# DLRM tower in raw Bass: one-hot lookup for small tables, indirect gather for large ones, a three-part bf16 Gram matrix and an fp32 MLP

A Trainium2 kernel in raw Bass, reviewed for correctness before it was run.

## The reference

~~~python
import numpy as np
import jax
import jax.numpy as jnp
def _softmax(x, axis=-1):
    return jax.nn.softmax(x, axis=axis)
def _gelu(x):
    return jax.nn.gelu(x, approximate=True)
def _silu(x):
    return jax.nn.silu(x)
def _sigmoid(x):
    return jax.nn.sigmoid(x)
def _layernorm(x, axis=-1, eps=1e-05):
    m = jnp.mean(x, axis=axis, keepdims=True)
    v = jnp.var(x, axis=axis, keepdims=True)
    return (x - m) / jnp.sqrt(v + eps)
def _scatter_add(tgt, idx, src, axis=0):
    return tgt.at[idx].add(src)
def _segment_sum(src, seg, n):
    return jax.ops.segment_sum(src, seg, n)
kernel_name = 'mk_dlrm_tower_d1_rec_r8_f8b1e9'
def setup_inputs(seed: int=0):
    np.random.seed(seed)
    _w = jnp.asarray
    def _rec_inputs():
        import jax
        import jax.numpy as jnp
        _tk = jax.random.key(seed)
        dense_ctx = jax.random.normal(jax.random.fold_in(_tk, 190), (512, 16), jnp.float32)
        ids = jnp.stack([jax.random.randint(jax.random.fold_in(_tk, 200 + f), (512,), 0, v, jnp.int32) for f, v in enumerate([1250, 1000, 125000, 125000, 1250, 1000, 1250, 1000, 125000, 1000, 12500, 1250, 125000, 125000, 12500, 1000, 125000, 1000, 12500, 125000, 1000, 1250, 125000, 1250, 1250, 125000, 1000, 12500, 1250, 12500, 125000, 1000, 12500, 12500, 12500, 1000, 125000, 125000, 125000, 12500, 1250, 12500, 1250, 1250, 12500, 1250, 1250, 1250, 1000, 1000])], axis=1)
        tbl_0 = 0.05 * jax.random.normal(jax.random.fold_in(_tk, 500 + 0), (1250, 16), jnp.float32)
        tbl_1 = 0.05 * jax.random.normal(jax.random.fold_in(_tk, 500 + 1), (1000, 16), jnp.float32)
        tbl_2 = 0.05 * jax.random.normal(jax.random.fold_in(_tk, 500 + 2), (125000, 16), jnp.float32)
        tbl_3 = 0.05 * jax.random.normal(jax.random.fold_in(_tk, 500 + 3), (125000, 16), jnp.float32)
        tbl_4 = 0.05 * jax.random.normal(jax.random.fold_in(_tk, 500 + 4), (1250, 16), jnp.float32)
        tbl_5 = 0.05 * jax.random.normal(jax.random.fold_in(_tk, 500 + 5), (1000, 16), jnp.float32)
        tbl_6 = 0.05 * jax.random.normal(jax.random.fold_in(_tk, 500 + 6), (1250, 16), jnp.float32)
        tbl_7 = 0.05 * jax.random.normal(jax.random.fold_in(_tk, 500 + 7), (1000, 16), jnp.float32)
        tbl_8 = 0.05 * jax.random.normal(jax.random.fold_in(_tk, 500 + 8), (125000, 16), jnp.float32)
        tbl_9 = 0.05 * jax.random.normal(jax.random.fold_in(_tk, 500 + 9), (1000, 16), jnp.float32)
        tbl_10 = 0.05 * jax.random.normal(jax.random.fold_in(_tk, 500 + 10), (12500, 16), jnp.float32)
        tbl_11 = 0.05 * jax.random.normal(jax.random.fold_in(_tk, 500 + 11), (1250, 16), jnp.float32)
        tbl_12 = 0.05 * jax.random.normal(jax.random.fold_in(_tk, 500 + 12), (125000, 16), jnp.float32)
        tbl_13 = 0.05 * jax.random.normal(jax.random.fold_in(_tk, 500 + 13), (125000, 16), jnp.float32)
        tbl_14 = 0.05 * jax.random.normal(jax.random.fold_in(_tk, 500 + 14), (12500, 16), jnp.float32)
        tbl_15 = 0.05 * jax.random.normal(jax.random.fold_in(_tk, 500 + 15), (1000, 16), jnp.float32)
        tbl_16 = 0.05 * jax.random.normal(jax.random.fold_in(_tk, 500 + 16), (125000, 16), jnp.float32)
        tbl_17 = 0.05 * jax.random.normal(jax.random.fold_in(_tk, 500 + 17), (1000, 16), jnp.float32)
        tbl_18 = 0.05 * jax.random.normal(jax.random.fold_in(_tk, 500 + 18), (12500, 16), jnp.float32)
        tbl_19 = 0.05 * jax.random.normal(jax.random.fold_in(_tk, 500 + 19), (125000, 16), jnp.float32)
        tbl_20 = 0.05 * jax.random.normal(jax.random.fold_in(_tk, 500 + 20), (1000, 16), jnp.float32)
        tbl_21 = 0.05 * jax.random.normal(jax.random.fold_in(_tk, 500 + 21), (1250, 16), jnp.float32)
        tbl_22 = 0.05 * jax.random.normal(jax.random.fold_in(_tk, 500 + 22), (125000, 16), jnp.float32)
        tbl_23 = 0.05 * jax.random.normal(jax.random.fold_in(_tk, 500 + 23), (1250, 16), jnp.float32)
        tbl_24 = 0.05 * jax.random.normal(jax.random.fold_in(_tk, 500 + 24), (1250, 16), jnp.float32)
        tbl_25 = 0.05 * jax.random.normal(jax.random.fold_in(_tk, 500 + 25), (125000, 16), jnp.float32)
        tbl_26 = 0.05 * jax.random.normal(jax.random.fold_in(_tk, 500 + 26), (1000, 16), jnp.float32)
        tbl_27 = 0.05 * jax.random.normal(jax.random.fold_in(_tk, 500 + 27), (12500, 16), jnp.float32)
        tbl_28 = 0.05 * jax.random.normal(jax.random.fold_in(_tk, 500 + 28), (1250, 16), jnp.float32)
        tbl_29 = 0.05 * jax.random.normal(jax.random.fold_in(_tk, 500 + 29), (12500, 16), jnp.float32)
        tbl_30 = 0.05 * jax.random.normal(jax.random.fold_in(_tk, 500 + 30), (125000, 16), jnp.float32)
        tbl_31 = 0.05 * jax.random.normal(jax.random.fold_in(_tk, 500 + 31), (1000, 16), jnp.float32)
        tbl_32 = 0.05 * jax.random.normal(jax.random.fold_in(_tk, 500 + 32), (12500, 16), jnp.float32)
        tbl_33 = 0.05 * jax.random.normal(jax.random.fold_in(_tk, 500 + 33), (12500, 16), jnp.float32)
        tbl_34 = 0.05 * jax.random.normal(jax.random.fold_in(_tk, 500 + 34), (12500, 16), jnp.float32)
        tbl_35 = 0.05 * jax.random.normal(jax.random.fold_in(_tk, 500 + 35), (1000, 16), jnp.float32)
        tbl_36 = 0.05 * jax.random.normal(jax.random.fold_in(_tk, 500 + 36), (125000, 16), jnp.float32)
        tbl_37 = 0.05 * jax.random.normal(jax.random.fold_in(_tk, 500 + 37), (125000, 16), jnp.float32)
        tbl_38 = 0.05 * jax.random.normal(jax.random.fold_in(_tk, 500 + 38), (125000, 16), jnp.float32)
        tbl_39 = 0.05 * jax.random.normal(jax.random.fold_in(_tk, 500 + 39), (12500, 16), jnp.float32)
        tbl_40 = 0.05 * jax.random.normal(jax.random.fold_in(_tk, 500 + 40), (1250, 16), jnp.float32)
        tbl_41 = 0.05 * jax.random.normal(jax.random.fold_in(_tk, 500 + 41), (12500, 16), jnp.float32)
        tbl_42 = 0.05 * jax.random.normal(jax.random.fold_in(_tk, 500 + 42), (1250, 16), jnp.float32)
        tbl_43 = 0.05 * jax.random.normal(jax.random.fold_in(_tk, 500 + 43), (1250, 16), jnp.float32)
        tbl_44 = 0.05 * jax.random.normal(jax.random.fold_in(_tk, 500 + 44), (12500, 16), jnp.float32)
        tbl_45 = 0.05 * jax.random.normal(jax.random.fold_in(_tk, 500 + 45), (1250, 16), jnp.float32)
        tbl_46 = 0.05 * jax.random.normal(jax.random.fold_in(_tk, 500 + 46), (1250, 16), jnp.float32)
        tbl_47 = 0.05 * jax.random.normal(jax.random.fold_in(_tk, 500 + 47), (1250, 16), jnp.float32)
        tbl_48 = 0.05 * jax.random.normal(jax.random.fold_in(_tk, 500 + 48), (1000, 16), jnp.float32)
        tbl_49 = 0.05 * jax.random.normal(jax.random.fold_in(_tk, 500 + 49), (1000, 16), jnp.float32)
        _rk = jax.random.fold_in(_tk, 7)
        W_top1 = 0.0283866 * jax.random.normal(jax.random.fold_in(_tk, 801), (1241, 512), jnp.float32)
        W_top2 = 0.0441942 * jax.random.normal(jax.random.fold_in(_tk, 802), (512, 256), jnp.float32)
        W_top3 = 0.0625 * jax.random.normal(jax.random.fold_in(_tk, 803), (256, 1), jnp.float32)
        b_top1 = jnp.zeros((512,), jnp.float32)
        b_top2 = jnp.zeros((256,), jnp.float32)
        return (dense_ctx, ids, tbl_0, tbl_1, tbl_2, tbl_3, tbl_4, tbl_5, tbl_6, tbl_7, tbl_8, tbl_9, tbl_10, tbl_11, tbl_12, tbl_13, tbl_14, tbl_15, tbl_16, tbl_17, tbl_18, tbl_19, tbl_20, tbl_21, tbl_22, tbl_23, tbl_24, tbl_25, tbl_26, tbl_27, tbl_28, tbl_29, tbl_30, tbl_31, tbl_32, tbl_33, tbl_34, tbl_35, tbl_36, tbl_37, tbl_38, tbl_39, tbl_40, tbl_41, tbl_42, tbl_43, tbl_44, tbl_45, tbl_46, tbl_47, tbl_48, tbl_49, W_top1, b_top1, W_top2, b_top2, W_top3)
    dense_ctx, ids, tbl_0, tbl_1, tbl_2, tbl_3, tbl_4, tbl_5, tbl_6, tbl_7, tbl_8, tbl_9, tbl_10, tbl_11, tbl_12, tbl_13, tbl_14, tbl_15, tbl_16, tbl_17, tbl_18, tbl_19, tbl_20, tbl_21, tbl_22, tbl_23, tbl_24, tbl_25, tbl_26, tbl_27, tbl_28, tbl_29, tbl_30, tbl_31, tbl_32, tbl_33, tbl_34, tbl_35, tbl_36, tbl_37, tbl_38, tbl_39, tbl_40, tbl_41, tbl_42, tbl_43, tbl_44, tbl_45, tbl_46, tbl_47, tbl_48, tbl_49, W_top1, b_top1, W_top2, b_top2, W_top3 = _rec_inputs()
    def _L0_rec_setup():
        import jax, jax.numpy as jnp
        import numpy as np
        _NUM_FIELDS = 50
        _I_IDX, _J_IDX = np.triu_indices(_NUM_FIELDS, k=1)
        key = jax.random.key(seed)
        x = jax.random.normal(key, (2048, _NUM_FIELDS, 16), dtype=jnp.float32)
        return {'x': x}
    _L0_rec_all = _L0_rec_setup()
    _L0_rec_in = {k: v for k, v in _L0_rec_all.items() if k in ()}
    del _L0_rec_all
    return {'dense_ctx': dense_ctx, 'ids': ids, 'tbl_0': tbl_0, 'tbl_1': tbl_1, 'tbl_2': tbl_2, 'tbl_3': tbl_3, 'tbl_4': tbl_4, 'tbl_5': tbl_5, 'tbl_6': tbl_6, 'tbl_7': tbl_7, 'tbl_8': tbl_8, 'tbl_9': tbl_9, 'tbl_10': tbl_10, 'tbl_11': tbl_11, 'tbl_12': tbl_12, 'tbl_13': tbl_13, 'tbl_14': tbl_14, 'tbl_15': tbl_15, 'tbl_16': tbl_16, 'tbl_17': tbl_17, 'tbl_18': tbl_18, 'tbl_19': tbl_19, 'tbl_20': tbl_20, 'tbl_21': tbl_21, 'tbl_22': tbl_22, 'tbl_23': tbl_23, 'tbl_24': tbl_24, 'tbl_25': tbl_25, 'tbl_26': tbl_26, 'tbl_27': tbl_27, 'tbl_28': tbl_28, 'tbl_29': tbl_29, 'tbl_30': tbl_30, 'tbl_31': tbl_31, 'tbl_32': tbl_32, 'tbl_33': tbl_33, 'tbl_34': tbl_34, 'tbl_35': tbl_35, 'tbl_36': tbl_36, 'tbl_37': tbl_37, 'tbl_38': tbl_38, 'tbl_39': tbl_39, 'tbl_40': tbl_40, 'tbl_41': tbl_41, 'tbl_42': tbl_42, 'tbl_43': tbl_43, 'tbl_44': tbl_44, 'tbl_45': tbl_45, 'tbl_46': tbl_46, 'tbl_47': tbl_47, 'tbl_48': tbl_48, 'tbl_49': tbl_49, 'W_top1': W_top1, 'b_top1': b_top1, 'W_top2': W_top2, 'b_top2': b_top2, 'W_top3': W_top3}
def reference(dense_ctx, ids, tbl_0, tbl_1, tbl_2, tbl_3, tbl_4, tbl_5, tbl_6, tbl_7, tbl_8, tbl_9, tbl_10, tbl_11, tbl_12, tbl_13, tbl_14, tbl_15, tbl_16, tbl_17, tbl_18, tbl_19, tbl_20, tbl_21, tbl_22, tbl_23, tbl_24, tbl_25, tbl_26, tbl_27, tbl_28, tbl_29, tbl_30, tbl_31, tbl_32, tbl_33, tbl_34, tbl_35, tbl_36, tbl_37, tbl_38, tbl_39, tbl_40, tbl_41, tbl_42, tbl_43, tbl_44, tbl_45, tbl_46, tbl_47, tbl_48, tbl_49, W_top1, b_top1, W_top2, b_top2, W_top3):
    import jax
    import jax.numpy as jnp
    def _L0_rec_ref(x):
        import jax, jax.numpy as jnp
        import numpy as np
        _NUM_FIELDS = 50
        _I_IDX, _J_IDX = np.triu_indices(_NUM_FIELDS, k=1)
        gram = jnp.einsum('bid,bjd->bij', x, x)
        return gram[:, _I_IDX, _J_IDX]
    e = jnp.stack([tbl_0[ids[:, 0]], tbl_1[ids[:, 1]], tbl_2[ids[:, 2]], tbl_3[ids[:, 3]], tbl_4[ids[:, 4]], tbl_5[ids[:, 5]], tbl_6[ids[:, 6]], tbl_7[ids[:, 7]], tbl_8[ids[:, 8]], tbl_9[ids[:, 9]], tbl_10[ids[:, 10]], tbl_11[ids[:, 11]], tbl_12[ids[:, 12]], tbl_13[ids[:, 13]], tbl_14[ids[:, 14]], tbl_15[ids[:, 15]], tbl_16[ids[:, 16]], tbl_17[ids[:, 17]], tbl_18[ids[:, 18]], tbl_19[ids[:, 19]], tbl_20[ids[:, 20]], tbl_21[ids[:, 21]], tbl_22[ids[:, 22]], tbl_23[ids[:, 23]], tbl_24[ids[:, 24]], tbl_25[ids[:, 25]], tbl_26[ids[:, 26]], tbl_27[ids[:, 27]], tbl_28[ids[:, 28]], tbl_29[ids[:, 29]], tbl_30[ids[:, 30]], tbl_31[ids[:, 31]], tbl_32[ids[:, 32]], tbl_33[ids[:, 33]], tbl_34[ids[:, 34]], tbl_35[ids[:, 35]], tbl_36[ids[:, 36]], tbl_37[ids[:, 37]], tbl_38[ids[:, 38]], tbl_39[ids[:, 39]], tbl_40[ids[:, 40]], tbl_41[ids[:, 41]], tbl_42[ids[:, 42]], tbl_43[ids[:, 43]], tbl_44[ids[:, 44]], tbl_45[ids[:, 45]], tbl_46[ids[:, 46]], tbl_47[ids[:, 47]], tbl_48[ids[:, 48]], tbl_49[ids[:, 49]]], axis=1)
    z = _L0_rec_ref(e)
    z = z.reshape(z.shape[0], -1)
    h = jnp.concatenate([z, dense_ctx], axis=1)
    h = jnp.maximum(h @ W_top1 + b_top1, 0.0)
    h = jnp.maximum(h @ W_top2 + b_top2, 0.0)
    y = h @ W_top3
    return y
_drawn_inputs = setup_inputs
def setup_inputs(seed=0):
    import zlib
    import numpy as np
    out = dict(_drawn_inputs(seed))
    spreads = {'b_top1': (0.0, 0.1), 'b_top2': (0.0, 0.1)}
    factors = {'tbl_0': 5.13,
     'tbl_1': 5.061,
     'tbl_2': 4.221,
     'tbl_3': 4.486,
     'tbl_4': 4.085,
     'tbl_5': 4.774,
     'tbl_6': 4.427,
     'tbl_7': 4.308,
     'tbl_8': 4.889,
     'tbl_9': 4.574,
     'tbl_10': 4.596,
     'tbl_11': 4.637,
     'tbl_12': 4.364,
     'tbl_13': 4.296,
     'tbl_14': 4.35,
     'tbl_15': 4.396,
     'tbl_16': 5.224,
     'tbl_17': 4.528,
     'tbl_18': 4.871,
     'tbl_19': 4.985,
     'tbl_20': 4.469,
     'tbl_21': 4.611,
     'tbl_22': 4.906,
     'tbl_23': 4.81,
     'tbl_24': 4.66,
     'tbl_25': 4.732,
     'tbl_26': 4.729,
     'tbl_27': 5.081,
     'tbl_28': 4.82,
     'tbl_29': 4.872,
     'tbl_30': 4.892,
     'tbl_31': 5.635,
     'tbl_32': 4.716,
     'tbl_33': 5.016,
     'tbl_34': 5.505,
     'tbl_35': 4.528,
     'tbl_36': 4.685,
     'tbl_37': 4.58,
     'tbl_38': 4.507,
     'tbl_39': 4.288,
     'tbl_40': 4.394,
     'tbl_41': 4.72,
     'tbl_42': 4.435,
     'tbl_43': 4.634,
     'tbl_44': 4.763,
     'tbl_45': 4.579,
     'tbl_46': 4.737,
     'tbl_47': 4.239,
     'tbl_48': 4.576,
     'tbl_49': 4.592}
    for name, (base, spread) in spreads.items():
        noise = np.random.default_rng([zlib.crc32(name.encode()), seed]).standard_normal(out[name].shape)
        drawn = base * np.exp(spread * noise) if base else spread * noise
        out[name] = jnp.asarray(drawn.astype(out[name].dtype))
    for name, factor in factors.items():
        out[name] = (out[name] * factor).astype(out[name].dtype)
    return out
~~~

## The kernel

A first version; none has passed the check yet.

The kernel fetches rows of the 26 small tables as one-hot matmuls, and rows of the 24 larger tables by indirect DMA and PE transposes. Each fp32 embedding is carried as three bf16 parts, and six part products stacked on 96 contraction rows give the pairwise dot products close to fp32 accuracy. The Gram matrix is packed by DMA into twelve K-slots that match a host-permuted `W_top1`, and three dense layers run in fp32. Explicit semaphores pipeline five engines over four batch tiles, with `tbl` sharing memory with `gram` and `tbl3` with `w1`.

~~~python
import concourse.bass as bass
from concourse import mybir
from contextlib import ExitStack
BATCH = 512
FIELDS = 50
DIM = 16
P = 128
TILES = BATCH // P
HIDDEN1, HIDDEN2 = 512, 256
ROWS = [1250, 1000, 125000, 125000, 1250, 1000, 1250, 1000, 125000, 1000, 12500, 1250, 125000, 125000, 12500,
        1000, 125000, 1000, 12500, 125000, 1000, 1250, 125000, 1250, 1250, 125000, 1000, 12500, 1250, 12500,
        125000, 1000, 12500, 12500, 12500, 1000, 125000, 125000, 125000, 12500, 1250, 12500, 1250, 1250, 12500,
        1250, 1250, 1250, 1000, 1000]
HI = 125
SMALL = [f for f in range(FIELDS) if ROWS[f] == 1250] + [f for f in range(FIELDS) if ROWS[f] == 1000]
BIG = [f for f in range(FIELDS) if ROWS[f] > 1250]
ORDER = SMALL + BIG
NS, NB = len(SMALL), len(BIG)
PAIRS = NS // 2
LO = [ROWS[f] // HI for f in SMALL]
LO_AT = [sum(LO[:s]) for s in range(NS + 1)]
PARTS = 3
K3 = PARTS * DIM
LEFT = [0, 1, 2, 0, 0, 1]
RIGHT = [0, 1, 0, 2, 1, 0]
KG = DIM * len(LEFT)
G12 = 12
SLOTS = 12
RECT_AT = {1: 0, 2: 12, 3: 36}
TRI_AT = 72
LAST_AT = 116
DENSE_AT, DENSE_SLOT = 72, 11
FINAL_AT = 88
SLOT_ROWS = [128] * 8 + [116] * 3 + [FINAL_AT + 1]
SPF = 8
FILLS = P // SPF
OH_RING = 8
ID_RING = 3
SPLIT_CHUNKS = [(0, 2), (2, 5), (5, 9), (9, PAIRS)]
def dlrm_tower(nc, a, out):
    f32, bf16, fp16, i32 = mybir.dt.float32, mybir.dt.bfloat16, mybir.dt.float16, mybir.dt.int32
    ALU = mybir.AluOpType
    ACT = mybir.ActivationFunctionType
    ctx = ExitStack()
    with ctx:
        def sb(name, shape, dt):
            return ctx.enter_context(nc.sbuf_tensor(name, shape, dt))
        def pb(name, shape, dt):
            return ctx.enter_context(nc.psum_tensor(name, shape, dt))
        def sem(name):
            return ctx.enter_context(nc.semaphore(name))
        id_scratch = nc.dram_tensor("id_scratch", (NS, BATCH), fp16, kind="Internal").ap()
        ids = sb("ids", [P, TILES, FIELDS], i32)
        ids_h = sb("ids_h", [P, TILES, NS], fp16)
        id_rows = sb("id_rows", [NS, BATCH], fp16)
        id_all = sb("id_all", [HI, ID_RING, 2, BATCH], fp16)
        iota_i = sb("iota_i", [HI, 18], i32)
        iota_f = sb("iota_f", [HI, 18], f32)
        ident = sb("ident", [P, P], f32)
        ident_b = sb("ident_b", [P, P], bf16)
        ident_h = sb("ident_h", [P, P], fp16)
        gram_mem = sb("gram_mem", [P, FIELDS * P], f32)
        gram = gram_mem[0:FIELDS, :].rearrange("i (j b) -> i j b", b=P)
        tbl = gram_mem[0:HI, 0:LO_AT[NS] * DIM].rearrange("p (l d) -> p l d", d=DIM)
        w1 = sb("w1", [P, SLOTS, HIDDEN1], f32)
        tbl3 = w1[0:HI, :, :].rearrange("p s n -> p (s n)")[:, 0:LO_AT[NS] * K3 // 2].bitcast(bf16)
        tbl3 = tbl3.rearrange("p (l k) -> p l k", k=K3)
        onehot = sb("onehot", [HI, OH_RING, BATCH], bf16)
        emb = sb("emb", [P, 2, NB, DIM], f32)
        emb3 = sb("emb3", [P, 2, NB, K3], bf16)
        lhs = sb("lhs", [KG, TILES, FIELDS, P], bf16)
        rhs = sb("rhs", [KG, TILES, FIELDS, P], bf16)
        z = sb("z", [P, SLOTS, P], f32)
        dense = sb("dense", [P, TILES, DIM], f32)
        dense_t = sb("dense_t", [DIM, BATCH], f32)
        w2 = sb("w2", [P, HIDDEN1 // P, HIDDEN2], f32)
        vec = sb("vec", [8, P], f32)
        vec_t = sb("vec_t", [P, 8], f32)
        h1 = sb("h1", [P, HIDDEN1 // P, P], f32)
        h2 = sb("h2", [P, HIDDEN2 // P, P], f32)
        y = sb("y", [P, TILES], f32)
        ps_look = [pb(f"ps_look{i}", [P, BATCH], f32) for i in range(2)]
        ps_tr = [pb(f"ps_tr{i}", [P, 1024], bf16) for i in range(2)]
        ps_gram = [pb(f"ps_gram{i}", [P, SPF, 64], f32) for i in range(2)]
        ps_h1 = pb("ps_h1", [P, HIDDEN1 // P, P], f32)
        ps_h2 = pb("ps_h2", [P, 512], f32)
        ps_ids = ps_tr[0][0:NS, 0:BATCH].bitcast(fp16)
        ps_dense = ps_h1[0:DIM, :, :]
        ps_vec = ps_h2[:, 0:8]
        ids_in = sem("ids_in")
        tbl_in = [sem(f"tbl_in{c}") for c in range(len(SPLIT_CHUNKS))]
        w1_in, w2_in, vec_in, dense_in = sem("w1_in"), sem("w2_in"), sem("vec_in"), sem("dense_in")
        ident_zero, ident_ok, ident_b_ok = sem("ident_zero"), sem("ident_ok"), sem("ident_b_ok")
        ident_h_ok = sem("ident_h_ok")
        iota_ok, iota_f_ok = sem("iota_ok"), sem("iota_f_ok")
        ids_h_ok, ids_turned, id_rows_ok = sem("ids_h_ok"), sem("ids_turned"), sem("id_rows_ok")
        id_scratch_ok = sem("id_scratch_ok")
        id_all_in = [sem(f"id_all_in{i}") for i in range(ID_RING)]
        pair_compared = sem("pair_compared")
        high_ok, rest_ok, mid_ok, tbl3_ok = sem("high_ok"), sem("rest_ok"), sem("mid_ok"), sem("tbl3_ok")
        onehot_ok, onehot_used = sem("onehot_ok"), sem("onehot_used")
        looked_up, look_copied = sem("looked_up"), sem("look_copied")
        rows_in = [sem(f"rows_in{t}") for t in range(TILES)]
        e_high, e_rest, e_mid, emb3_ok = sem("e_high"), sem("e_rest"), sem("e_mid"), sem("emb3_ok")
        turned, turned_copied = sem("turned"), sem("turned_copied")
        small_ops = [sem(f"small_ops{i}") for i in range(2)]
        big_ops = [sem(f"big_ops{i}") for i in range(TILES)]
        gram_ok = sem("gram_ok")
        gram_out_act, gram_out_dve = sem("gram_out_act"), sem("gram_out_dve")
        z_in = sem("z_in")
        dense_turned, dense_t_ok, vec_turned, vec_t_ok = (sem("dense_turned"), sem("dense_t_ok"),
                                                          sem("vec_turned"), sem("vec_t_ok"))
        layer1, h1_ok, layer2, h2_ok = sem("layer1"), sem("h1_ok"), sem("layer2"), sem("h2_ok")
        layer3, y_ok, out_ok = sem("layer3"), sem("y_ok"), sem("out_ok")
        moves = [(RECT_AT[g], 12 * g, 0, 12, 0, 12 * g) for g in (1, 2, 3)]
        moves += [(TRI_AT + 11 * g, 11, 0, 11, 12 * g, 12 * g + 1) for g in range(4)]
        moves += [(LAST_AT, 12, 2 * q, 2, 12 * q, 48) for q in range(4)]
        moves += [(FINAL_AT, 1, DENSE_SLOT, 1, 48, 49)]
        Z_COUNT = 16 * (len(moves) + 1)
        copies = [(0, 48, 0, 16), (0, 64, 0, 32), (1, 0, 0, 32), (1, 32, 0, 16), (1, 48, 32, 16),
                  (1, 64, 16, 16), (1, 80, 0, 16)]
        OPS_COUNT = 16 * len(copies)
        block = ctx.enter_context(nc.Block())
        @block.sync
        def _(sp):
            sp.dma_start(ids[:, :, :], a["ids"].rearrange("(p t) f -> p t f", t=TILES)).then_inc(ids_in, 16)
            sp.dma_start(vec[0:4, :], a["b_top1"].rearrange("(c p) -> c p", p=P)).then_inc(vec_in, 16)
            sp.dma_start(vec[4:6, :], a["b_top2"].rearrange("(c p) -> c p", p=P)).then_inc(vec_in, 16)
            sp.dma_start(vec[6:8, :], a["W_top3"].rearrange("(c p) n -> c (p n)", p=P)).then_inc(vec_in, 16)
            sp.dma_start(dense[:, :, :], a["dense_ctx"].rearrange("(p t) d -> p t d", t=TILES)).then_inc(dense_in, 16)
            sp.wait_ge(id_rows_ok, 1)
            sp.dma_start(id_scratch, id_rows[:, :]).then_inc(id_scratch_ok, 16)
            sp.wait_ge(id_scratch_ok, 16)
            for q in range(PAIRS):
                if q >= ID_RING:
                    sp.wait_ge(pair_compared, q - ID_RING + 1)
                src = id_scratch[2 * q:2 * q + 2, :].rearrange("(o f) b -> o f b", o=1).broadcast_to((HI, 2, BATCH))
                sp.dma_start(id_all[:, q % ID_RING, :, :], src).then_inc(id_all_in[q % ID_RING], 16)
                if q == 4:
                    sp.dma_start(w2[:, :, :], a["W_top2"].rearrange("(c p) n -> p c n", p=P)).then_inc(w2_in, 16)
            def spread(tiles, fields, done):
                for side, row, src, rows in copies:
                    dst = (lhs, rhs)[side]
                    sp.dma_start(dst[row:row + rows, tiles, fields, :],
                                 lhs[src:src + rows, tiles, fields, :]).then_inc(done, 16)
            def spread_big(t):
                sp.wait_ge(turned_copied, 3 * (t + 1))
                spread(slice(t, t + 1), slice(NS, FIELDS), big_ops[t])
            def fill_z(t):
                if t >= 1:
                    sp.wait_ge(layer1, t)
                sp.dma_start(z[DENSE_AT:DENSE_AT + DIM, DENSE_SLOT, :], dense_t[:, t * P:(t + 1) * P]).then_inc(z_in, 16)
                sp.wait_ge(gram_out_act, FILLS // 2 * (t + 1))
                sp.wait_ge(gram_out_dve, FILLS // 2 * (t + 1))
                for row, rows, slot, slots, i, j in moves:
                    sp.dma_start(z[row:row + rows, slot:slot + slots, :], gram[i:i + rows, j:j + slots, :]).then_inc(z_in, 16)
            spread_big(0)
            sp.wait_ge(look_copied, NS)
            spread(slice(0, 1), slice(0, NS), small_ops[0])
            for s in range(0, SLOTS, 4):
                sp.dma_start(w1[:, s:s + 4, :], a["w1_slots"][:, s:s + 4, :]).then_inc(w1_in, 16)
            spread(slice(1, TILES), slice(0, NS), small_ops[1])
            sp.wait_ge(dense_t_ok, 1)
            spread_big(1)
            fill_z(0)
            fill_z(1)
            for t in range(2, TILES):
                spread_big(t)
                fill_z(t)
            sp.wait_ge(y_ok, TILES)
            sp.dma_start(out.rearrange("(p t) o -> p (t o)", t=TILES), y[:, :]).then_inc(out_ok, 16)
            sp.wait_ge(out_ok, 16)
        @block.gpsimd
        def _(pool):
            pool.memset(ident[:, :], 0.0).then_inc(ident_zero, 1)
            pool.iota(iota_i[:, 0:10], pattern=[[1, 10]], base=0, channel_multiplier=10)
            pool.iota(iota_i[:, 10:18], pattern=[[1, 8]], base=0, channel_multiplier=8).then_inc(iota_ok, 1)
            pool.wait_ge(ident_zero, 1)
            pool.affine_select(out=ident[:, :], in_=ident[:, :], compare_op=ALU.not_equal, fill=1.0, base=0,
                               pattern=[[-1, P]], channel_multiplier=1).then_inc(ident_ok, 1)
            pool.wait_ge(ids_in, 16)
            for t in range(TILES):
                if t >= 2:
                    pool.wait_ge(emb3_ok, t - 1)
                for k, f in enumerate(BIG):
                    pool.indirect_dma_start(
                        out=emb[:, t % 2, k, :], out_offset=None, in_=a[f"tbl_{f}"],
                        in_offset=bass.IndirectOffsetOnAxis(ap=ids[:, t, NS + k:NS + k + 1], axis=0),
                    ).then_inc(rows_in[t], 16)
        @block.scalar
        def _(act):
            for c, (q0, q1) in enumerate(SPLIT_CHUNKS):
                for s in range(2 * q0, 2 * q1):
                    act.dma_start(tbl[:, LO_AT[s]:LO_AT[s + 1], :],
                                  a[f"tbl_{SMALL[s]}"].rearrange("(p l) d -> p l d", l=LO[s])).then_inc(tbl_in[c], 16)
            def split_tables(c):
                q0, q1 = SPLIT_CHUNKS[c]
                at = slice(LO_AT[2 * q0], LO_AT[2 * q1])
                act.wait_ge(tbl_in[c], 32 * (q1 - q0))
                act.activation(tbl3[:, at, 0:DIM], tbl[:, at, :], ACT.Copy).then_inc(high_ok, 1)
                act.wait_ge(rest_ok, c + 1)
                act.activation(tbl3[:, at, DIM:2 * DIM], tbl[:, at, :], ACT.Copy).then_inc(mid_ok, 1)
            def copy_looked(q):
                act.wait_ge(looked_up, q + 1)
                for e in range(2):
                    act.activation(lhs[0:K3, :, 2 * q + e, :],
                                   ps_look[q % 2][64 * e:64 * e + K3, :].rearrange("k (t p) -> k t p", p=P),
                                   ACT.Copy).then_inc(look_copied, 1)
            def copy_turned(t):
                for g in range(3):
                    n = 3 * t + g
                    act.wait_ge(turned, n + 1)
                    act.activation(lhs[0:K3, t, NS + 8 * g:NS + 8 * g + 8, :],
                                   ps_tr[n % 2][0:K3, :].rearrange("k (f b) -> k f b", f=8),
                                   ACT.Copy).then_inc(turned_copied, 1)
            def gram_out(t):
                if t >= 1:
                    act.wait_ge(z_in, Z_COUNT * t)
                for k in range(1, FILLS, 2):
                    act.wait_ge(gram_ok, FILLS * t + k + 1)
                    act.activation(gram[:, :, SPF * k:SPF * k + SPF],
                                   ps_gram[k % 2][0:FIELDS, :, 0:FIELDS].rearrange("i b j -> i j b"),
                                   ACT.Copy).then_inc(gram_out_act, 1)
            split_tables(0)
            for q in range(PAIRS):
                for c in range(1, len(SPLIT_CHUNKS)):
                    if q == SPLIT_CHUNKS[c][0] - 2:
                        split_tables(c)
                copy_looked(q)
                if q == 8:
                    copy_turned(0)
            copy_turned(1)
            gram_out(0)
            gram_out(1)
            for t in range(2, TILES):
                copy_turned(t)
                gram_out(t)
        @block.vector
        def _(dve):
            dve.wait_ge(ident_ok, 1)
            dve.tensor_copy(ident_h[:, :], ident[:, :]).then_inc(ident_h_ok, 1)
            dve.wait_ge(ids_in, 16)
            dve.tensor_copy(ids_h[:, :, :], ids[:, :, 0:NS]).then_inc(ids_h_ok, 1)
            dve.tensor_copy(ident_b[:, :], ident[:, :]).then_inc(ident_b_ok, 1)
            dve.wait_ge(iota_ok, 1)
            dve.tensor_copy(iota_f[:, :], iota_i[:, :]).then_inc(iota_f_ok, 1)
            dve.wait_ge(ids_turned, 1)
            dve.tensor_copy(id_rows[:, :], ps_ids).then_inc(id_rows_ok, 1)
            dve.wait_ge(dense_turned, 1)
            dve.tensor_copy(dense_t[:, :].rearrange("d (t p) -> d t p", p=P), ps_dense).then_inc(dense_t_ok, 1)
            dve.wait_ge(vec_turned, 1)
            dve.tensor_copy(vec_t[:, :], ps_vec).then_inc(vec_t_ok, 1)
            def split_tables(c):
                q0, q1 = SPLIT_CHUNKS[c]
                at = slice(LO_AT[2 * q0], LO_AT[2 * q1])
                dve.wait_ge(high_ok, c + 1)
                dve.tensor_tensor(tbl[:, at, :], tbl[:, at, :], tbl3[:, at, 0:DIM], ALU.subtract).then_inc(rest_ok, 1)
                dve.wait_ge(mid_ok, c + 1)
                dve.tensor_tensor(tbl3[:, at, 2 * DIM:K3], tbl[:, at, :], tbl3[:, at, DIM:2 * DIM],
                                  ALU.subtract).then_inc(tbl3_ok, 1)
            def split_rows(t):
                e, e3 = emb[:, t % 2, :, :], emb3[:, t % 2, :, :]
                dve.wait_ge(rows_in[t], 16 * NB)
                if t >= 2:
                    dve.wait_ge(turned, 3 * (t - 1))
                dve.tensor_copy(e3[:, :, 0:DIM], e).then_inc(e_high, 1)
                dve.wait_ge(e_high, t + 1)
                dve.tensor_tensor(e, e, e3[:, :, 0:DIM], ALU.subtract).then_inc(e_rest, 1)
                dve.wait_ge(e_rest, t + 1)
                dve.tensor_copy(e3[:, :, DIM:2 * DIM], e).then_inc(e_mid, 1)
                dve.wait_ge(e_mid, t + 1)
                dve.tensor_tensor(e3[:, :, 2 * DIM:K3], e, e3[:, :, DIM:2 * DIM], ALU.subtract).then_inc(emb3_ok, 1)
            n = 0
            dve.wait_ge(iota_f_ok, 1)
            split_tables(0)
            for q in range(PAIRS):
                for c in range(1, len(SPLIT_CHUNKS)):
                    if q == SPLIT_CHUNKS[c][0] - 1:
                        split_tables(c)
                dve.wait_ge(id_all_in[q % ID_RING], 16 * (q // ID_RING + 1))
                base = 0 if LO[2 * q] == 10 else 10
                for lo in range(LO[2 * q]):
                    for e in range(2):
                        if n >= OH_RING:
                            dve.wait_ge(onehot_used, n - OH_RING + 1)
                        last = dve.tensor_scalar(onehot[:, n % OH_RING, :], id_all[:, q % ID_RING, e, :],
                                                 iota_f[:, base + lo:base + lo + 1], None, ALU.is_equal)
                        last.then_inc(onehot_ok, 1)
                        n += 1
                dve.wait_ge(onehot_ok, n)
                dve.sem_inc(pair_compared, 1)
                if q == 7:
                    split_rows(0)
            split_rows(1)
            def gram_out(t):
                if t >= 1:
                    dve.wait_ge(z_in, Z_COUNT * t)
                for k in range(0, FILLS, 2):
                    dve.wait_ge(gram_ok, FILLS * t + k + 1)
                    dve.tensor_copy(gram[:, :, SPF * k:SPF * k + SPF],
                                    ps_gram[k % 2][0:FIELDS, :, 0:FIELDS].rearrange("i b j -> i j b")
                                    ).then_inc(gram_out_dve, 1)
            def relu1(t):
                dve.wait_ge(layer1, t + 1)
                if t >= 1:
                    dve.wait_ge(layer2, t)
                for c in range(HIDDEN1 // P):
                    dve.tensor_scalar(h1[:, c, :], ps_h1[:, c, :], vec_t[:, c:c + 1], 0.0, ALU.add, ALU.max
                                      ).then_inc(h1_ok, 1)
            def relu2(t):
                dve.wait_ge(layer2, t + 1)
                if t >= 1:
                    dve.wait_ge(layer3, t)
                for c in range(HIDDEN2 // P):
                    dve.tensor_scalar(h2[:, c, :], ps_h2[:, c * P:(c + 1) * P], vec_t[:, 4 + c:5 + c], 0.0,
                                      ALU.add, ALU.max).then_inc(h2_ok, 1)
                dve.wait_ge(layer3, t + 1)
                dve.tensor_copy(y[:, t:t + 1], ps_h2[:, 2 * P:2 * P + 1]).then_inc(y_ok, 1)
            gram_out(0)
            gram_out(1)
            relu1(0)
            relu2(0)
            split_rows(2)
            relu1(1)
            gram_out(2)
            relu2(1)
            relu1(2)
            split_rows(3)
            gram_out(3)
            relu2(2)
            relu1(3)
            relu2(3)
        @block.tensor
        def _(pe):
            pe.wait_ge(ident_h_ok, 1)
            pe.wait_ge(ids_h_ok, 1)
            for t in range(TILES):
                last = pe.transpose(ps_ids[:, t * P:(t + 1) * P], ids_h[:, t, :], ident_h[:, :])
            last.then_inc(ids_turned, 1)
            pe.wait_ge(dense_in, 16)
            for t in range(TILES):
                last = pe.transpose(ps_dense[:, t, :], dense[:, t, :], ident[:, :])
            last.then_inc(dense_turned, 1)
            pe.wait_ge(vec_in, 48)
            pe.transpose(ps_vec, vec[:, :], ident[0:8, 0:8]).then_inc(vec_turned, 1)
            pe.wait_ge(ident_b_ok, 1)
            pe.wait_ge(id_rows_ok, 1)
            def turn(t):
                pe.wait_ge(emb3_ok, t + 1)
                for g in range(3):
                    n = 3 * t + g
                    if n >= 2:
                        pe.wait_ge(turned_copied, n - 1)
                    for k in range(8):
                        last = pe.transpose(ps_tr[n % 2][0:K3, k * P:(k + 1) * P], emb3[:, t % 2, 8 * g + k, :],
                                            ident_b[:, :])
                    last.then_inc(turned, 1)
            n = 0
            for q in range(PAIRS):
                for c, (q0, q1) in enumerate(SPLIT_CHUNKS):
                    if q == q0:
                        pe.wait_ge(tbl3_ok, c + 1)
                if q >= 2:
                    pe.wait_ge(look_copied, 2 * (q - 1))
                lo_n = LO[2 * q]
                for lo in range(lo_n):
                    for e in range(2):
                        pe.wait_ge(onehot_ok, n + 1)
                        last = pe.matmul(ps_look[q % 2][64 * e:64 * e + K3, :],
                                         lhsT=tbl3[:, LO_AT[2 * q + e] + lo, :], rhs=onehot[:, n % OH_RING, :],
                                         start=lo == 0, stop=lo == lo_n - 1)
                        last.then_inc(onehot_used, 1)
                        n += 1
                pe.wait_ge(onehot_used, n)
                pe.sem_inc(looked_up, 1)
                if q == 8:
                    turn(0)
            turn(1)
            def gram_tile(t):
                pe.wait_ge(small_ops[min(t, 1)], OPS_COUNT)
                pe.wait_ge(big_ops[t], OPS_COUNT)
                for k in range(FILLS):
                    m = FILLS * t + k
                    if m >= 2:
                        pe.wait_ge((gram_out_dve, gram_out_act)[k % 2], (m - 2) // 2 + 1)
                    for s in range(SPF):
                        b = SPF * k + s
                        last = pe.matmul(ps_gram[k % 2][0:FIELDS, s, 0:FIELDS], lhsT=lhs[:, t, :, b],
                                         rhs=rhs[:, t, :, b], start=True, stop=True)
                    last.then_inc(gram_ok, 1)
            def first(t):
                pe.wait_ge(z_in, Z_COUNT * (t + 1))
                pe.wait_ge(w1_in, 48)
                if t == 0:
                    pe.wait_ge(dense_t_ok, 1)
                else:
                    pe.wait_ge(h1_ok, 4 * t)
                for c in range(HIDDEN1 // P):
                    for s in range(SLOTS):
                        r = SLOT_ROWS[s]
                        last = pe.matmul(ps_h1[:, c, :], lhsT=w1[0:r, s, c * P:(c + 1) * P], rhs=z[0:r, s, :],
                                         start=s == 0, stop=s == SLOTS - 1)
                last.then_inc(layer1, 1)
            def second(t):
                pe.wait_ge(h1_ok, 4 * (t + 1))
                pe.wait_ge(w2_in, 16)
                if t == 0:
                    pe.wait_ge(vec_t_ok, 1)
                else:
                    pe.wait_ge(y_ok, t)
                for c in range(HIDDEN2 // P):
                    for k in range(HIDDEN1 // P):
                        last = pe.matmul(ps_h2[:, c * P:(c + 1) * P], lhsT=w2[:, k, c * P:(c + 1) * P],
                                         rhs=h1[:, k, :], start=k == 0, stop=k == HIDDEN1 // P - 1)
                last.then_inc(layer2, 1)
                pe.wait_ge(h2_ok, 2 * (t + 1))
                for c in range(HIDDEN2 // P):
                    last = pe.matmul(ps_h2[:, 2 * P:2 * P + 1], lhsT=h2[:, c, :], rhs=vec_t[:, 6 + c:7 + c],
                                     start=c == 0, stop=c == HIDDEN2 // P - 1)
                last.then_inc(layer3, 1)
            gram_tile(0)
            gram_tile(1)
            first(0)
            second(0)
            turn(2)
            first(1)
            gram_tile(2)
            second(1)
            first(2)
            turn(3)
            gram_tile(3)
            second(2)
            first(3)
            second(3)
def slot_rows():
    def pair(i, j):
        x, y = sorted((ORDER[i], ORDER[j]))
        return x * FIELDS - x * (x + 1) // 2 + y - x - 1
    where = []
    for j in range(FIELDS):
        for i in range(j):
            g = j // G12
            if j >= 48:
                at = (DENSE_SLOT, FINAL_AT) if i == 48 else (2 * (i // 12) + j - 48, LAST_AT + i % 12)
            elif i < G12 * g:
                at = (j - G12 * g, RECT_AT[g] + i)
            else:
                at = (j - G12 * g - 1, TRI_AT + 11 * g + i - G12 * g)
            where.append((*at, pair(i, j)))
    where += [(DENSE_SLOT, DENSE_AT + d, FIELDS * (FIELDS - 1) // 2 + d) for d in range(DIM)]
    return where
_INS = ["dense_ctx", "ids"] + [f"tbl_{f}" for f in range(FIELDS)] + ["w1_slots", "b_top1", "W_top2", "b_top2", "W_top3"]
def kernel(**inputs):
    import numpy as _np
    import concourse.bacc as _bacc
    from concourse import mybir as _mybir
    from concourse.bass_utils import run_bass_kernel_spmd as _run
    given = {name: _np.asarray(x) for name, x in inputs.items()}
    given["ids"] = given["ids"][:, ORDER]
    w1 = given["W_top1"]
    slots = _np.zeros((P, SLOTS, HIDDEN1), w1.dtype)
    where = _np.array(slot_rows())
    slots[where[:, 1], where[:, 0]] = w1[where[:, 2]]
    given["w1_slots"] = slots
    nc = _bacc.Bacc("TRN2", target_bir_lowering=False, num_devices=1)
    arrays, aps = {}, {}
    for name in _INS:
        x = _np.ascontiguousarray(given[name])
        arrays[f"in_{name}"] = x
        aps[name] = nc.dram_tensor(f"in_{name}", x.shape, _mybir.dt.from_np(x.dtype), kind="ExternalInput").ap()
    out = nc.dram_tensor("out_0", (BATCH, 1), _mybir.dt.float32, kind="ExternalOutput").ap()
    dlrm_tower(nc, aps, out)
    r = _run(nc, [arrays], core_ids=[0])
    return r.results[0]["out_0"]
~~~

## The check

The check is the build for the chip, then a run in the instruction-level simulator with its race detector on. The run must end, and the outputs must be finite and agree with the reference within bounds. The ways it can end:

A. it passes
B. a data race: two accesses to the same memory (SBUF, PSUM or DRAM) that nothing orders, a PSUM bank conflict among them
C. a semaphore race: a wait that different increments can meet, or an increment or clear that is not ordered with a wait and can change what the wait sees
D. deadlock or hang: instructions wait on each other for ever, whether the build finds the cycle, the simulator stops, or the run times out
E. NaN or inf turns up in an output or on the way
F. wrong values: finite, but they differ from the reference by more than the check allows
G. a read of memory that was never written or still holds another tile's data, or an access out of bounds
H. the build refuses the kernel: no space, an operand or instruction that the hardware rules do not allow, or a check of the builder such as low-precision accumulation
I. the chip stops the program with an error

## The review, before the run

**Space.** The SBUF tensors add up to about 194 kB per partition, under the roughly 208 KiB usable. PSUM is eight tensors of 2 KiB, exactly eight banks. `tbl` needs 236·16 = 3776 of 6400 floats, and `tbl3` needs 5664 of 6144.

**Aliases.**
- `w1` is loaded only after `sp.wait_ge(look_copied, NS)`. That follows every lookup matmul, so no reader of `tbl3` remains.
- `gram` overwrites `tbl` only after `gram_ok`. PE reaches that point after `tbl3_ok` has counted four chunks.
- `ps_ids`, `ps_dense` and `ps_vec` borrow banks. PE waits for `id_rows_ok`, `dense_t_ok` and `vec_t_ok` before using each bank again.

**Lookup ring.** There are 236 one-hots in 8 slots. DVE waits for `onehot_used >= n-7` and PE for `onehot_ok >= n+1`. `id_all` has three slots, each with its own semaphore. A slot is refilled after `pair_compared >= q-2`, which is raised only after `dve.wait_ge(onehot_ok, n)`. PE reuses `ps_look[q % 2]` after `look_copied >= 2(q-1)`.

The two interleaved accumulation groups of a pair sit on partitions 0–47 and 64–111, which are different quadrants. The Trainium skill's PSUM page makes a start clear bits per bank and quadrant, so neither disturbs the other.

**Deadlock, lookup phase.** ACT starts chunk c at pair c0-2 and DVE joins at c0-1. At chunk 3, ACT blocks before `copy_looked(7)`. DVE needs only pair 7 on PE, whose wait `look_copied >= 12` is met by `copy_looked(5)`. `turn(0)` needs `emb3_ok`, raised at q = 7, and `copy_turned(0)` follows `copy_looked(8)`.

**Deadlock, tail.** The four engine orders agree. `gram_out(1)` needs z_in 208, which `fill_z(0)` supplies. `fill_z(1)` needs `layer1 >= 1`, from `first(0)` after `gram_tile(1)`. `turn(2)`, `spread_big(2)` and `gram_tile(2)` follow one another, and tile 3 repeats the pattern.

**Counts.** `Z_COUNT` is 16·13 = 208, for twelve moves and one dense copy. The next tile's first increment comes after PE has waited for the full previous total, so no wait can be met early. `OPS_COUNT` is 112, `rows_in` 384, `vec_in` 48, `w1_in` 48 and `tbl_in` 32 per pair. Every shared DMA semaphore is awaited at its full total.

**Reuse.**
- `emb` is refilled after `emb3_ok >= t-1`; `emb3` is rewritten after `turned >= 3(t-1)`.
- `ps_gram` alternates by k parity and waits for the matching drain count.
- `ps_h1` waits for `h1_ok`, `ps_h2` for `y_ok`, `h1` for `layer2`, `h2` for `layer3` and `z` for `layer1`.

**Same-engine reads.** `split_rows` waits after each step. `vec_t` has no direct DVE wait before `relu1(0)`. However, `rest_ok` → ACT → `mid_ok` → DVE comes between them, so in-order completion covers it. The first `iota` also relies on in-order completion of its engine.

**Layout.** RECT fills rows 0–71, TRI 72–115 and LAST 116–127 in slots 0–7. Slot 11 holds dense at 72–87 and the last pair at 88. This matches `SLOT_ROWS` (128, 116, 89), so no unwritten `z` row is read. `slot_rows()` agrees with `moves`, and unused triangle entries meet zero weights. Batch 4p+t is used consistently for ids, dense and output. A small row is p·LO+l, the same as the iota columns.

**Numerics.** Ids up to 1249 are exact in fp16. `copies` realises `LEFT` and `RIGHT`. The dropped products are near 2^-27 relative. A one-hot sum reproduces each bf16 part exactly.

**Least trust.** Concurrent accesses that are disjoint only by stride deserve the least trust. ACT and DVE interleave `gram[:, :, SPF * k:SPF * k + SPF]`. ACT also writes `lhs[0:K3, :, 2 * q + e, :]` while `spread_big(0)` reads other fields of tile 0. Element by element these never overlap, but a coarse detector could object. The size-changing `bitcast` of `w1` and the column-64 matmul output are the main build risks.

Chances: A 0.65, B 0.10, C 0.03, D 0.04, E 0.02, F 0.06, G 0.03, H 0.06, I 0.01.

Forecast: A

## The result

The version passed the check.

## Why

No earlier try and no run with a part left out is shown. The pass decides the outcome; the margins below come from reading the code, and every slip named is not run.

**Handing over a finished pair.** `pe.sem_inc(looked_up, 1)` and `dve.sem_inc(pair_compared, 1)` are not attached to a compute instruction. The Trainium skill's PSUM page says that a sequencer-only increment can fire while earlier engine work is still in flight. `pe.wait_ge(onehot_used, n)` and `dve.wait_ge(onehot_ok, n)` come first, so every matmul or compare of the pair has completed. Without the first wait, ACT could copy `ps_look` before the last matmul had landed.

**The id ring.** Up to `ID_RING` = 3 pairs are loading or in use at once, each slot on its own `id_all_in[q % ID_RING]`. The skill's DMA page warns that two DMAs in flight on one semaphore can meet a wait early. With a single shared semaphore, a later pair's increments could admit DVE to rows that had not landed. `z_in` is shared, but every wait is at a full total of 208 per tile, and the next tile's first DMA follows `sp.wait_ge(layer1, t)`.

**Chunked split of the tables.** ACT enters chunk c at `SPLIT_CHUNKS[c][0] - 2` and DVE at `- 1`. Chunk 1 starts at pair 2, so ACT's test matches at q = 0, the earliest possible trip. With `- 3` it would ask for q = -1 and never match. ACT, whose block comes first, would then wait in `copy_looked(1)` for pair 1. DVE, whose block comes later, would wait in chunk 1 for `high_ok` 2 before making pair 1's one-hots, and neither would move.

**Order of the last tiles.** PE runs `first(2)`, `turn(3)`, `gram_tile(3)`; DVE runs `relu1(2)`, `split_rows(3)`, `gram_out(3)`. `turn(3)` needs `emb3_ok` 4 from `split_rows(3)`, which stands behind `relu1(2)`, which needs `layer1` 3 from `first(2)`. If PE ran `turn(3)` before `first(2)`, the DVE code, earlier in the text, would wait in `relu1(2)` for `first(2)`. PE, later in the text, would wait in `turn(3)` for `split_rows(3)`. That would be a deadlock.

**Shared memory.** `w1` overlays `tbl3`, and its load follows `sp.wait_ge(look_copied, NS)`. All 26 copies imply that all lookup matmuls are done. A count of 24 or less could let weights overwrite table parts still to be read; 25 already implies that `looked_up` reached 13. `gram` overlays `tbl`; ACT and DVE write it only after `gram_ok`, and PE has by then passed `tbl3_ok` 4.

**Two groups in one bank.** The matmuls of a pair interleave in `ps_look[q % 2]` at partitions 0–47 and 64–111, which are different quadrants. With the second output at partition 32, the two would overlap on partitions 32–47.

**Values.** The seven `copies` give exactly `LEFT` and `RIGHT`, so six part products are kept and only mid·low, low·mid and low·low are dropped. Pairs share one row factor because 14 tables have factor 10 and 12 have factor 8, both even counts. An odd count of factor-10 tables would have left one pair with two different `LO` values.

**Not settled.** One pass does not show how much error was left under the bound, nor which waits are redundant. It shows that the interleaved writes of `gram` and the field-disjoint use of `lhs` are accepted by this race detector. It does not show whether the detector works byte by byte or found an ordering.

## On a chip

The pass leaves open how the fp32 matmuls and ScalarE's fp32-to-bf16 copies round on a chip, and whether real timing would expose an ordering that this run did not exercise. Nothing shown settles either; the code orders its PSUM banks and its in-flight DMAs by semaphore, so reading it gives no specific reason to expect a difference.

## The review in hindsight

The forecast was right. What decided it was walking the engine orders against each other and checking that shared DMA semaphores are awaited at full totals, so that coarse race detection and build rules were the main doubts it named; the run removed both.

One step was looser than it reads: "`turn(2)`, `spread_big(2)` and `gram_tile(2)` follow one another, and tile 3 repeats the pattern." That chain does repeat for tile 3, but its place among the other stages does not. For tile 2, PE runs `turn(2)` before `first(1)` and DVE runs `split_rows(2)` before `relu1(1)`. For tile 3, PE runs `first(2)` before `turn(3)` and DVE runs `relu1(2)` before `split_rows(3)`. With DVE in that order PE has to run `first(2)` ahead of `turn(3)`, and it does, so it holds; the review did not write that case out.

The review does not mention the detached `pe.sem_inc(looked_up, 1)` or the wait before it. For `pair_compared` it rightly names `dve.wait_ge(onehot_ok, n)`, but does not say why the wait must stand before an increment that carries no completion of its own.

## What to carry to other kernels

When a semaphore is raised by a separate increment instead of by the producing instruction, look just before it for a wait that covers that producer's completion, or for an explicit drain of its engine. When several DMAs share a semaphore, check that each wait asks for the full total and that later increments cannot start before it is met; otherwise give each ring slot its own. When hand-ordered stages span engines, write out each engine's order for every tile, because the last tile's order may differ from the others, and a change on one engine can close a cycle with another engine's order.
